# Four-layer graph network with routed expert feed-forwards and edge attention

A Trainium2 kernel in raw Bass, and a series of changes to it. Each change is traced through the code, then its result is given.

The node features stay in `X`, and each layer adds its result to them: edge sums, two kinds of edge attention, and feed-forwards whose tokens are routed to experts by `moe`. `build` only records instructions: each of the five queues keeps a list, and each recorded instruction, a `load` apart, returns a token that names a semaphore stream and a count in it. `emit`, run from `finish`, turns the tokens in `w` into `wait_ge` calls and skips any that the same queue has already waited for. Edge work runs over 415 tiles through `pipeline`, whose stages pass tiles through small rings of SBUF buffers and PSUM banks, with tokens kept in `Past` tables. Between phases `phase` makes every queue wait for the streams so far, except those in `but` and `apart`, and hands the regions `big` and `small` out again, from the positions in `keep` if it is given.

## The inputs

The reference program's inputs, by name, type and shape:

~~~text
x: float32 [3125, 256]
src: int32 [50000]
dst: int32 [50000]
edge_attr_256: float32 [50000, 256]
L0_gnn_W: float32 [256, 256]
L0_gnn_b: float32 [256]
L0_ffn_Wr: float32 [256, 8]
L0_ffn_W1s: float32 [256, 1024]
L0_ffn_b1s: float32 [1024]
L0_ffn_W2s: float32 [1024, 256]
L0_ffn_b2s: float32 [256]
L0_ffn_W1p: float32 [8, 256, 1024]
L0_ffn_b1p: float32 [8, 1024]
L0_ffn_W2p: float32 [8, 1024, 256]
L0_ffn_b2p: float32 [8, 256]
L1_gnn_W1: float32 [256, 512]
L1_gnn_b1: float32 [512]
L1_gnn_bn_gamma: float32 [512]
L1_gnn_bn_beta: float32 [512]
L1_gnn_W2: float32 [512, 256]
L1_gnn_b2: float32 [256]
L1_gnn_ln_w: float32 [256]
L1_gnn_ln_b: float32 [256]
L1_gnn_gn_w: float32 [256]
L1_gnn_gn_b: float32 [256]
L1_gnn_gn_ms: float32 [256]
L1_ffn_router_w: float32 [32, 256]
L1_ffn_router_b: float32 [32]
L1_ffn_W1: float32 [32, 256, 64]
L1_ffn_b1: float32 [32, 64]
L1_ffn_W2: float32 [32, 64, 256]
L1_ffn_b2: float32 [32, 256]
L2_gnn_W_s: float32 [256, 256]
L2_gnn_W_t: float32 [256, 256]
L2_gnn_W_attn: float32 [1, 256]
L2_gnn_W_fc: float32 [256, 256]
L2_gnn_b_fc: float32 [256]
L2_ffn_gate_w: float32 [256, 16]
L2_ffn_gate_b: float32 [16]
L2_ffn_w1: float32 [16, 256, 512]
L2_ffn_b1: float32 [16, 512]
L2_ffn_w2: float32 [16, 512, 256]
L2_ffn_b2: float32 [16, 256]
L2_ffn_gamma: float32 [256]
L2_ffn_beta: float32 [256]
L3_gnn_W: float32 [256, 256]
L3_gnn_attn_l: float32 [4, 64]
L3_gnn_attn_r: float32 [4, 64]
L3_ffn_W_fx: float32 [256, 512]
L3_ffn_b_fx: float32 [512]
L3_ffn_W_x: float32 [256, 512]
L3_ffn_b_x: float32 [512]
L3_ffn_W_slice: float32 [64, 64]
L3_ffn_b_slice: float32 [64]
L3_ffn_W_q: float32 [64, 64]
L3_ffn_W_k: float32 [64, 64]
L3_ffn_W_v: float32 [64, 64]
L3_ffn_W_out: float32 [512, 256]
L3_ffn_b_out: float32 [256]
L3_ffn_temperature: float32 [1, 8, 1, 1]
~~~

## The kernel

This version passes the check below. Parts that the changes do not touch are left out, as marked.

~~~python
from contextlib import ExitStack
import numpy as np
import concourse.bass as bass
import concourse.mybir as mybir
F32 = mybir.dt.float32
I32 = mybir.dt.int32
U32 = mybir.dt.uint32
BF16 = mybir.dt.bfloat16
ALU = mybir.AluOpType
ACT = mybir.ActivationFunctionType
AXX = mybir.AxisListType.X
N = 3125
D = 256
T = 25
PT = 125
NE = 50000
EC = 400
NTE = 415
EP = 416
BIG = 1.0e30
EPS = 1e-5
class Stream:
    def __init__(self, new_sem, step, limit):
        self.new_sem, self.step, self.limit = new_sem, step, limit
        self.n = 0
        self.at = []
    def next(self):
        if self.n % self.limit == 0:
            self.sem = self.new_sem()
        self.n += 1
        val = self.step * ((self.n - 1) % self.limit + 1)
        self.at.append((self.sem, val))
        return (self, self.n - 1)
class Queue:
    def __init__(self, prog, name, etype):
        self.prog, self.name, self.etype = prog, name, etype
        self.ops = []
        self.stream = prog.stream(1, 4000)
        self.pending = []
    def _add(self, fn, w, tok):
        waits = list(self.pending) + [x for x in w if x is not None]
        self.pending = []
        self.ops.append((fn, waits, tok))
        return tok
    def __call__(self, method, *args, w=(), **kw):
        def fn(eng):
            a = [x() if callable(x) else x for x in args]
            k = {n: (x() if callable(x) else x) for n, x in kw.items()}
            return bound(eng, method)(*a, **k)
        return self._add(fn, w, self.stream.next())
    def dma(self, stream, *args, w=(), indirect=False, **kw):
        def fn(eng):
            a = [x() if callable(x) else x for x in args]
            return eng.indirect_dma_start(*a, **kw) if indirect else eng.dma_start(*a, **kw)
        return self._add(fn, w, stream.next())
    def load(self, ap, hold, hi, w=()):
        nc = self.prog.nc
        def fn(eng):
            _, vals = nc.values_load_multi_w_load_instructions(
                ap, engines=(self.etype,), min_val=0, max_val=hi,
                skip_runtime_bounds_check_because="tile numbers are sums of comparisons, bounded by the shapes")
            hold[:] = list(vals)
            return None
        return self._add(fn, w, None)
    def emit(self, eng):
        seen = {}
        for fn, waits, tok in self.ops:
            need = {}
            for s, i in waits:
                if seen.get(s, -1) < i:
                    need[s] = max(need.get(s, -1), i)
            for s, i in need.items():
                seen[s] = i
                sem, val = s.at[i]
                eng.wait_ge(sem, val)
            ins = fn(eng)
            if tok is not None:
                s, i = tok
                ins.then_inc(s.at[i][0], s.step)
# ... lines 80 to 89 left out
class Prog:
    def __init__(self, nc, ctx):
# ... lines 92 to 95 left out
        E = mybir.EngineType
# ... lines 97 to 102 left out
    def new_sem(self):
        self.nsem += 1
        return self.ctx.enter_context(self.nc.semaphore(f"sem{self.nsem}"))
    def stream(self, step=16, limit=2000):
        s = Stream(self.new_sem, step, limit)
        self.streams.append(s)
        return s
    def barrier(self, but=()):
        last = [(s, s.n - 1) for s in self.streams if s.n and s not in but and s not in self.apart]
        for q in self.queues:
            q.pending += last
class Past(dict):
    def get(self, key, default=None):
        parts = key if isinstance(key, tuple) else (key,)
        k = min(x for x in parts if isinstance(x, int))
        return default if k < 0 else self[key]
def pipeline(n, stages):
    top = max(lag for lag, _ in stages)
    for i in range(n + top):
        for lag, fn in stages:
            if 0 <= i - lag < n:
                fn(i - lag)
def build(nc, a, out):
    ctx = ExitStack()
    with ctx:
        pr = Prog(nc, ctx)
        V, A, P, G, S = pr.V, pr.A, pr.P, pr.G, pr.S
        def sb(name, shape, dt=F32):
            return ctx.enter_context(nc.sbuf_tensor(name, shape, dt))
        def dram(name, shape, dt=F32):
            return nc.dram_tensor(name, shape, dt, kind="Internal").ap()
        bank = [ctx.enter_context(nc.psum_tensor(f"bank{i}", [128, 512], F32)) for i in range(8)]
        cst = sb("cst", [128, 512 + EP])
        ident = cst[:, 0:128]
        tri = cst[:, 128:256]
        ones = cst[:, 256:384]
# ... lines 139 to 143 left out
        X = sb("X", [PT, T * D])
# ... lines 145 to 161 left out
        WREG = 32768
        GREG = 6400
# ... lines 164 to 166 left out
        def W(cols, dt=F32):
            o = pos["w"]
            pos["w"] += cols
            assert pos["w"] <= WREG, pos
            x = big[:, o:o + cols]
            return x if dt is F32 else x.bitcast(dt)
        def g(cols, dt=F32):
            o = pos["g"]
            pos["g"] += cols
            assert pos["g"] <= GREG, pos
            x = small[:, o:o + cols]
            return x if dt is F32 else x.bitcast(dt)
        def phase(but=(), keep=None):
            pr.barrier(but)
            if keep is None:
                pos["w"] = pos["g"] = 0
            else:
                pos["w"], pos["g"] = keep
# ... lines 185 to 199 left out
        def xt(t):
            return X[:, t * D:(t + 1) * D]
        def loads(*pairs, w=()):
            toks = []
            for i, (dst, src) in enumerate(pairs):
                toks.append(S.dma(dl[i % 8], dst, src, w=list(w) + ([toks[i - 8]] if i >= 8 else [])))
            return toks
# ... lines 207 to 215 left out
        def ln_apply(t, o, w=(), src=None):
            return V("tensor_scalar", o, (src or xt)(t), mv[0:PT, 2 * t:2 * t + 1], rs[0:PT, t:t + 1],
                     ALU.subtract, ALU.mult, w=w)
        def group(val, n, C, TP, wt, al, outs=None, w=()):
            oh = al((n * C + 1) // 2, BF16)
            sc = al(n * C)
# ... lines 222 to 338 left out
        def scatter_src(count):
            for c in range(len(src_done), min(len(src_done) + count, EC)):
                src_done.append(G.dma(sctS[c % 4], out=recs, out_offset=bass.IndirectOffsetOnAxis(ap=rowS[:, c:c + 1], axis=0),
                                      in_=pkS[:, c:c + 1], in_offset=None, indirect=True,
                                      w=src_ready + ([src_done[c - 4]] if c >= 4 else [])))
        def idx(ix, k):
            return bass.IndirectOffsetOnAxis(ap=ix[:, k:k + 1], axis=0)
        class Flip:
            def __init__(self, banks, bufs):
                self.banks, self.bufs, self.n, self.free, self.bfree = banks, bufs, 0, {}, {}
# ... lines 349 to 360 left out
            def release(self, slot, toks):
                self.bfree[slot] = toks
        def load_offsets(q, wi, hold, k, hi, w):
            if k % 16 == 0:
                hold.append([])
                q.load(wi[0:1, k:min(k + 16, EP)], hold[-1], hi, w=w)
            return hold[k // 16], k % 16
        def edge_sum(table, acc, width, wi, step, w=(), msg=None, extra=None, ix=None):
            RG, RO, LAG = 8, 4, 3
# ... lines 370 to 373 left out
            def s_gather(k):
                tk["g", k] = G.dma(gat[k % RG], out=gb[k % RG], out_offset=None, in_=table, in_offset=idx(idxD, k),
                                   indirect=True, w=list(w) + [tk.get(("mm", k - RG))])
                if ix:
                    ix(k, tk)
# ... lines 379 to 388 left out
            def s_add(k):
                h, j = load_offsets(V, wi, vals, k, 24 * step, w)
                dst = lambda: acc[0:PT, bass.ds(h[j], width)]
                tk["add", k] = V("tensor_tensor", dst, dst, bank[k % 4][0:PT, 0:width], ALU.add,
                                 w=[tk["mm", k], tk.get(("add", k - 1))])
            pipeline(NTE, [(0, s_gather), (1, s_oh), (LAG, s_add)])
            return tk["add", NTE - 1]
        def out_tab(acc, w):
            return S.dma(dS, tabA.rearrange("(t p) d -> p t d", p=PT), acc[0:PT, 0:T * D].rearrange("p (t d) -> p t d", d=D), w=w)
        def xw(acc, mats, store, w=()):
            r = ln_stats()
            xn = [g(D) for _ in range(2)]
            fl = Flip([0, 1], [g(2 * 128) for _ in range(2)])
            fin = Past()
            for t in range(T):
                x = ln_apply(t, xn[t % 2][0:PT, :], w=[r] + fin.get((t - 2, "x"), []))
                o, y, slot = fl(xn[t % 2], PT, w=[x])
                ms = []
                for i, mat in enumerate(mats):
                    bi = 2 + 2 * i + t % 2
                    for c in range(2):
                        m = P("matmul", bank[bi][0:PT, 0:D], o[:, c, 0:PT], mat[:, c * D:(c + 1) * D], start=(c == 0), stop=(c == 1),
                              w=[y, fin.get((t - 2, i))] + list(w))
                    fin[t, i] = store(t, i, bank[bi][0:PT, 0:D], m, xn[t % 2][0:PT, :], x)
                    ms.append(m)
                fin[t, "x"] = [y] + [fin[t, i] for i in range(len(mats))]
                fl.release(slot, ms[-1:])
            return [fin[T - 1, i] for i in range(len(mats))]
# ... lines 417 to 420 left out
        def st0(t, i, ps, m, xn, x):
            return V("tensor_scalar", acc[0:PT, t * D:(t + 1) * D], ps, dis[0:PT, t:t + 1], None, ALU.mult, w=[m])
# ... lines 423 to 431 left out
        def moe(layer, E, K, F, NT, wkey, ecols, b1key, b2key, rkey, rbkey, shared=False, post=None, nsrc=0):
# ... lines 433 to 436 left out
            C = T * K
# ... lines 438 to 459 left out
            wt = g(64)
            wi1, wi2, tix = g(64, I32), g(64, I32), g(64, I32)
            si, ri = g(C, I32), g(C, I32)
            m8 = g(T * 8)
            i8 = g(T * 8, U32)
            keep = pos["w"], pos["g"]
            xn = [g(D) for _ in range(3)]
            fl = Flip([0, 1], [g(2 * 128) for _ in range(2)])
            lg = g(T * E)
            if shared:
                hsh = [g(8 * 128)]
                ysh = g(D)
            used, fin, hfree, yfree, mdone = Past(), Past(), None, None, None
            dxn = [pr.stream() for _ in range(3)]
            sh_banks = {}
            for t in range(T):
                x = ln_apply(t, xn[t % 3][0:PT, :], w=[r] + used.get(t - 3, []))
                q = S.dma(dxn[t % 3], tabA[t * PT:(t + 1) * PT, :], xn[t % 3][0:PT, :], w=[x])
                o, y, slot = fl(xn[t % 3], PT, w=[x])
                used[t] = [q, y]
                b = bank[2]
                for c in range(2):
                    m = P("matmul", b[0:PT, 0:E], o[:, c, 0:PT], rw[:, c * E:(c + 1) * E], start=(c == 0), stop=(c == 1),
                          w=[y, fin.get(t - 1)] + lr)
                lt = lg[0:PT, t * E:(t + 1) * E]
                fin[t] = V("tensor_tensor", lt, b[0:PT, 0:E], rb[0:PT, :], ALU.add, w=[m] + lr)
                mx = V("max", out=m8[0:PT, 8 * t:8 * t + 8], in_=lt, w=[fin[t]])
                mdone = V("max_index", out=i8[0:PT, 8 * t:8 * t + 8], in_max=m8[0:PT, 8 * t:8 * t + 8], in_values=lt, w=[mx])
# ... lines 488 to 532 left out
            for c in range(C):
                sc_d.append(G.dma(sct[c % 4], out=mtok[layer], out_offset=bass.IndirectOffsetOnAxis(ap=ri[0:PT, c:c + 1], axis=0),
                                  in_=tk_ap[:, c:c + 1], in_offset=None, indirect=True, w=[r_t] + ([sc_d[c - 4]] if c >= 4 else [])))
            lt_ = S.dma(dS, tix, mtok[layer].rearrange("(p k) f -> p (k f)", p=128), w=sc_d[-4:])
            tw = []
            pos["g"] = keep[1]
            pr.barrier(wst)
            wtk = [(s, s.n - 1) for s in wst]
            nh = (F + 511) // 512
            fw = min(F, 512)
            xg = [g(D) for _ in range(3)]
            xgT = [g(2 * 128) for _ in range(2)]
            hb = [g(fw) for _ in range(2 * nh)]
            hT = [g(nch * 128) for _ in range(1)]
            bsel = [g(8) for _ in range(2)]
            ysb = [g(D) for _ in range(2)]
            fl2 = Flip([0, 1], xgT)
            dy = [pr.stream() for _ in range(2)]
            tk = Past()
            pv, vv = [], []
            def s_g(k):
                scatter_src(nsrc)
                tk["g", k] = G.dma(gat[k % 3], out=xg[k % 3], out_offset=None, in_=tabA,
                                   in_offset=bass.IndirectOffsetOnAxis(ap=tix[:, k:k + 1], axis=0), indirect=True,
                                   w=[lt_, tk.get(("fl", k - 3))] + tw)
            def s_t(k):
                o, y, slot = fl2(xg[k % 3], 128, w=[tk["g", k]])
                tk["fl", k] = y
                tk["xT", k] = (o, y, slot)
            def s_1(k):
                o, y, slot = tk["xT", k]
                if k % 16 == 0:
                    pv.append([])
                    vv.append([])
                    P.load(wi1[0:1, k:k + 16], pv[-1], (E - 1) * ecols, w=[wi_t])
                    V.load(wi2[0:1, k:k + 16], vv[-1], (E - 1) * nch, w=[wi_t])
                ph, vh, j = pv[k // 16], vv[k // 16], k % 16
                bs = V("tensor_copy", bsel[k % 2][0:hc, 0:nch], lambda: b1[0:hc, bass.ds(vh[j], nch)], w=[tk.get(("act", k - 2))] + lr)
                tk["bs", k] = bs
                for hf in range(nh):
                    b = bank[2 + hf]
                    for c in range(2):
                        m = P("matmul", b[:, 0:fw], o[:, c, :], lambda c=c, hf=hf: big[:, bass.ds(ph[j] + (c * F + hf * 512), fw)],
                              start=(c == 0), stop=(c == 1), w=[y, tk.get(("hcp", hf, k - 1))] + wtk)
                    h = V("tensor_copy", hb[nh * (k % 2) + hf][:, 0:fw], b[:, 0:fw], w=[m, tk.get(("tr", hf, k - 2))])
                    tk["hcp", hf, k] = h
                fl2.release(slot, [m])
            def s_2(k):
                for hf in range(nh):
                    nb = min(4, nch)
                    b = bank[4 + hf]
                    for j in range(nb):
                        m = P("transpose", b[0:hc, j * 128:j * 128 + 128], hb[nh * (k % 2) + hf][:, j * hc:(j + 1) * hc], ident[:, :],
                              w=[tk["hcp", hf, k], tk.get(("actb", hf, k - 1))])
                    tk["tr", hf, k] = m
                    for j in range(nb):
                        f = 4 * hf + j
                        ac = A("activation", hT[0][0:hc, f * 128:(f + 1) * 128], b[0:hc, j * 128:j * 128 + 128],
                               ACT.Gelu if layer == 0 else ACT.Relu, bias=bsel[k % 2][0:hc, f:f + 1],
                               w=[m, tk["bs", k], tk.get(("y", k - 1))])
                    tk["actb", hf, k] = ac
                tk["act", k] = ac
                ph, j = pv[k // 16], k % 16
                b = bank[6 + k % 2]
                for f in range(nch):
                    m = P("matmul", b[:, 0:D], hT[0][0:hc, f * 128:(f + 1) * 128],
                          lambda f=f: big[0:hc, bass.ds(ph[j] + (w2off + f * D), D)], start=(f == 0), stop=(f == nch - 1),
                          w=[ac, tk.get(("cp", k - 2))])
                tk["y", k] = m
                cp = V("tensor_copy", ysb[k % 2], b[:, 0:D], w=[m, tk.get(("st", k - 2))])
                tk["cp", k] = cp
                tk["st", k] = S.dma(dy[k % 2], ytab[k * 128:(k + 1) * 128, :], ysb[k % 2], w=[cp])
# ... lines 605 to 647 left out
        def add_x(t, tp, x):
            return V("tensor_tensor", xt(t), xt(t), tp, ALU.add, w=[x])
        def relu_x(t, tp, x):
            return V("scalar_tensor_tensor", out=xt(t), in0=tp, scalar=0.0, in1=xt(t), op0=ALU.max, op1=ALU.add, w=[x])
        def finish():
            phase()
            S.dma(dS, out.rearrange("(t p) d -> p t d", p=PT), X[:, :].rearrange("p (t d) -> p t d", d=D))
            phase()
            S._add(lambda eng: eng.nop(), [], S.stream.next())
            block = ctx.enter_context(nc.Block())
            @block.vector
            def _(eng):
                V.emit(eng)
            @block.scalar
            def _(eng):
                A.emit(eng)
            @block.tensor
            def _(eng):
                P.emit(eng)
            @block.gpsimd
            def _(eng):
                G.emit(eng)
            @block.sync
            def _(eng):
                S.emit(eng)
        moe(0, 8, 2, 1024, 56, "L0_w", 4096, "L0_b1", "L0_b2", "L0_wr", "L0_br", shared=True, post=add_x, nsrc=8)
        phase()
        acc = W(T * D)
        h1 = W(4 * N)
        h2 = W(2 * N)
        ea = [g(D) for _ in range(6)]
        keep = pos["w"], pos["g"]
        r = ln_stats()
        for t in range(T):
            x = ln_apply(t, acc[0:PT, t * D:(t + 1) * D], w=[r])
        tt = out_tab(acc, [x])
        pr.barrier()
        def ea_gather(k, tk):
            tk["ea", k] = G.dma(gat2[k % 6], out=ea[k % 6], out_offset=None, in_=a["ea"], in_offset=idx(eidD, k), indirect=True,
                                w=[tk.get(("ea_u", k - 6))])
        def msg1(k, gb, gt, tk):
            x = V("tensor_tensor", gb, gb, ea[k % 6], ALU.add, w=[gt, tk["ea", k]])
            tk["ea_u", k] = x
            return A("activation", gb, gb, ACT.Relu, w=[x])
# ... lines 692 to 747 left out
        def vt(o, x, y, op, w):
            return V("tensor_tensor", o, x, y, op, w=[w])
        def all_mean(src, dst, w):
            p = V("tensor_reduce", s1[:, 0:1], src, AXX, ALU.add, w=[w])
            p = P("matmul", bank[6][:, 0:1], ones[:, :], s1[:, 0:1], start=True, stop=True, w=[p])
            return V("tensor_scalar", dst, bank[6][:, 0:1], 1.0 / D, None, ALU.mult, w=[p])
        def rsq(o, x, w):
            p = A("activation", o, x, ACT.Sqrt, bias=epsT[:, 0:1], w=[w])
            return V("reciprocal", o, o, w=[p])
# ... lines 757 to 783 left out
        tmp = [g(D) for _ in range(2)]
        free, un = Past(), Past()
        for t in range(T):
            b = bank[t % 2]
            for o in range(2):
                m = P("transpose", b[0:PT, o * 128:(o + 1) * 128], h2v[:, o, t * PT:(t + 1) * PT], ident[:, :], w=[x, free.get(t - 2)])
            y = ln_apply(t, tmp[t % 2][0:PT, :], w=[un.get(t - 2)])
            y = V("tensor_tensor", xt(t), xt(t), tmp[t % 2][0:PT, :], ALU.add, w=[y])
            un[t] = y
            free[t] = V("tensor_tensor", xt(t), xt(t), b[0:PT, 0:D], ALU.add, w=[y, m])
        moe(1, 32, 1, 64, 56, "L1f_w", 384, "L1f_b1", "L1f_b2", "L1f_wr", "L1f_br", post=relu_x, nsrc=4)
        phase()
        scatter_src(EC)
        DL = D + 1
        ps, pt_, acc = W(T * DL), W(T * DL), W(T * D)
        wi2 = [W(EP, I32), W(EP, I32)]
        wat8 = W(D)
        jk2 = W(D)
        Ecol, TM, TS, NM = W(EP), W(EP), W(EP), W(EP)
        Mw, Sw, nMw, rden = W(32), W(32), W(32), W(32)
        raw, lo = W(EP, I32), W(EP, I32)
        bigI = W(128)
        wat = W(D)
        keep = pos["w"], 0
        ms, mt = g(2 * D), g(2 * D)
        wl = loads((ms, a["L2_Ws"]), (mt, a["L2_Wt"]), (wat, a["L2_wa"]))
        ldS = S.dma(dS, raw, recs.rearrange("(p k) f -> p (k f)", p=128), w=[(q, q.n - 1) for q in sctS])
        V("tensor_scalar", idxS[:, :], raw, 7, None, ALU.logical_shift_right, w=[ldS])
        x = V("tensor_scalar", lo, raw, 127, None, ALU.bitwise_and, w=[ldS])
        V("tensor_copy", locS[:, :], lo, w=[x])
        V("tensor_scalar", bigI, ident, BIG, None, ALU.mult)
        x8 = V("tensor_scalar", wat8, wat, 0.8, None, ALU.mult, w=wl)
        x = None
        for q, f in ((0, wtS), (1, wtD)):
            x = V("tensor_scalar", Ecol, f[:, :], float(DL), None, ALU.mult, w=[x])
            x = V("tensor_copy", wi2[q], Ecol, w=[x])
        junk = [None]
        def st2(t, i, p, m, xn, x):
            o = (ps, pt_)[i][0:PT, t * DL:(t + 1) * DL]
            y = A("activation", o[:, 0:D], p, ACT.Copy, w=[m])
            junk[0] = V("scalar_tensor_tensor", out=jk2[0:PT, :], in0=o[:, 0:D], scalar=0.2, in1=wat[0:PT, :], op0=ALU.mult, op1=ALU.mult,
                        accum_out=o[:, D:DL], w=[y, junk[0]] + wl)
            return junk[0]
        r = xw(None, [ms, mt], st2, w=wl)
        S.dma(dS, tabT.rearrange("(t p) d -> p t d", p=PT), pt_[0:PT, :].rearrange("p (t d) -> p t d", d=DL), w=r)
        phase(keep=keep)
        gb = [g(DL) for _ in range(8)]
        oh = [g(128) for _ in range(4)]
        ohT = [g(128) for _ in range(2)]
        jk = g(D)
        dg = [g(128) for _ in range(2)]
        no = [g(128) for _ in range(2)]
        ek = [g(128) for _ in range(2)]
        tk, vals = Past(), []
        def pa_g(k):
            tk["g", k] = G.dma(gat[k % 8], out=gb[k % 8], out_offset=None, in_=tabT, in_offset=idx(idxS, k), indirect=True,
                               w=[tk.get(("z", k - 8))])
        def pa_1(k):
            o = V("tensor_scalar", oh[k % 4][:, 0:PT], iota[:, 0:PT], locS[:, k:k + 1], None, ALU.is_equal, w=[tk.get(("Z", k - 4))])
            tk["oh", k] = o
            t = P("transpose", bank[k % 2][0:PT, 0:128], oh[k % 4][:, 0:PT], ident[:, :], w=[o, tk.get(("oT", k - 2))])
            tk["oT", k] = A("activation", ohT[k % 2][0:PT, :], bank[k % 2][0:PT, 0:128], ACT.Copy, w=[t, tk.get(("z", k - 2))])
        def pa_2(k):
            h, j = load_offsets(P, wi2[0], vals, k, 24 * DL, [])
            b = bank[2 + k % 2]
            P("matmul", b[:, 0:DL], ohT[k % 2][0:PT, :], lambda: ps[0:PT, bass.ds(h[j], DL)], start=True, stop=False,
              w=[tk["oT", k], tk.get(("e", k - 2))])
            tk["z", k] = P("matmul", b[:, 0:DL], ident[:, :], gb[k % 8], start=False, stop=True, w=[tk["g", k]])
        def pa_3(k):
            z = bank[2 + k % 2]
            e = V("scalar_tensor_tensor", out=jk, in0=z[:, 0:D], scalar=0.0, in1=wat8, op0=ALU.max, op1=ALU.mult,
                  accum_out=Ecol[:, k:k + 1], w=[tk["z", k], tk.get(("e", k - 1))])
            e = V("tensor_tensor", Ecol[:, k:k + 1], Ecol[:, k:k + 1], z[:, D:DL], ALU.add, w=[e])
            tk["e", k] = e
            d = V("tensor_scalar", dg[k % 2], ident[:, :], Ecol[:, k:k + 1], None, ALU.mult, w=[e, tk.get(("Z", k - 2))])
            n_ = V("tensor_scalar", no[k % 2], iota[:, :], locS[:, k:k + 1], 1.0, ALU.is_equal, ALU.subtract, w=[tk.get(("Z", k - 2))])
            b = bank[4 + k % 2]
            P("matmul", b[0:PT, 0:128], oh[k % 4][:, 0:PT], dg[k % 2], start=True, stop=False, w=[d, tk.get(("ex", k - 2)), tk.get(("mx", k - 2))])
            m = P("matmul", b[0:PT, 0:128], no[k % 2][:, 0:PT], bigI, start=False, stop=True, w=[n_])
            tk["Z", k] = m
        def pa_4(k):
            b = bank[4 + k % 2]
            x = V("tensor_reduce", TM[0:PT, k:k + 1], b[0:PT, 0:128], AXX, ALU.max, w=[tk["Z", k]])
            tk["mx", k] = x
            x = V("tensor_scalar", NM[0:PT, k:k + 1], TM[0:PT, k:k + 1], -1.0, None, ALU.mult, w=[x])
            tk["ex", k] = A("activation", ek[k % 2][0:PT, :], b[0:PT, 0:128], ACT.Exp, bias=NM[0:PT, k:k + 1],
                            accum_out=TS[0:PT, k:k + 1], w=[x, tk["mx", k]])
        pipeline(NTE, [(0, pa_g), (1, pa_1), (2, pa_2), (3, pa_3), (4, pa_4)])
        phase(keep=keep)
        def combine(i, src, dst, w, pen, jnk):
            return V("tensor_tensor_reduce", out=jnk, in0=src, in1=pen, scale=1.0, scalar=-4.0 * BIG, op0=ALU.add, op1=ALU.max,
                     accum_out=dst, w=w)
        pen = [g(EP) for _ in range(2)]
        ex = [g(EP) for _ in range(2)]
        jk = g(EP)
        cs = Past()
        for i in range(T):
            p = pen[i % 2][0:PT, 0:NTE]
            x = V("tensor_scalar", p, wtS[0:PT, 0:NTE], float(i), None, ALU.is_equal, w=[cs.get(i - 2)])
            x = V("tensor_scalar", p, p, BIG, -BIG, ALU.mult, ALU.add, w=[x])
            x = combine(i, TM[0:PT, 0:NTE], Mw[0:PT, i:i + 1], [x], p, p)
            x = V("tensor_scalar", nMw[0:PT, i:i + 1], Mw[0:PT, i:i + 1], -1.0, None, ALU.mult, w=[x])
            x = A("activation", ex[i % 2][0:PT, 0:NTE], p, ACT.Exp, bias=nMw[0:PT, i:i + 1], w=[x, cs.get((i - 2, "s"))])
            cs[i] = x
            cs[i, "s"] = V("tensor_tensor_reduce", out=jk[0:PT, 0:NTE], in0=ex[i % 2][0:PT, 0:NTE], in1=TS[0:PT, 0:NTE], scale=1.0,
                           scalar=0.0, op0=ALU.mult, op1=ALU.add, accum_out=Sw[0:PT, i:i + 1], w=[x, cs.get((i - 1, "s"))])
        x = V("tensor_scalar", Sw[0:PT, 0:T], Sw[0:PT, 0:T], 1e-30, None, ALU.max, w=[cs[T - 1, "s"]])
        rd = V("reciprocal", rden[0:PT, 0:T], Sw[0:PT, 0:T], w=[x])
        row = [g(2 * D + 2) for _ in range(3)]
        dr = [pr.stream() for _ in range(3)]
        un = Past()
        for t in range(T):
            o = row[t % 3][0:PT, :]
            x = ln_apply(t, o[:, DL:DL + D], w=[un.get(t - 3)])
            y = V("tensor_scalar", o[:, DL:DL + D], o[:, DL:DL + D], rden[0:PT, t:t + 1], None, ALU.mult, w=[x, rd])
            y2 = V("tensor_copy", o[:, DL + D:DL + D + 1], nMw[0:PT, t:t + 1], w=[un.get(t - 3)])
            y3 = V("tensor_copy", o[:, 0:DL], ps[0:PT, t * DL:(t + 1) * DL], w=[un.get(t - 3)])
            un[t] = S.dma(dr[t % 3], tabB[t * PT:(t + 1) * PT, :], o, w=[y, y2, y3])
        V("memset", acc[0:PT, :], 0.0)
        phase(keep=keep)
        RB = 6
# ... lines 905 to 911 left out
        def pb_g(k):
            tk["g", k] = G.dma(gat[k % RB], out=gb[k % RB], out_offset=None, in_=tabB, in_offset=idx(idxD, k), indirect=True,
                               w=[tk.get(("mm", k - RB))])
        def pb_1(k):
            o = V("tensor_scalar", oh[k % 2][:, 0:PT], iota[:, 0:PT], locD[:, k:k + 1], None, ALU.is_equal, w=[tk.get(("t", k - 2))])
            t = P("transpose", bank[k % 2][0:PT, 0:128], oh[k % 2][:, 0:PT], ident[:, :], w=[o, tk.get(("oT", k - 2))])
            tk["t", k] = t
            tk["oT", k] = A("activation", ohT[k % 2][0:PT, :], bank[k % 2][0:PT, 0:128], ACT.Copy, w=[t, tk.get(("z", k - 2))])
        def pb_2(k):
            h, j = load_offsets(P, wi2[1], vals, k, 24 * DL, [])
            b = bank[2 + k % 2]
            P("matmul", b[:, 0:DL], ohT[k % 2][0:PT, :], lambda: pt_[0:PT, bass.ds(h[j], DL)], start=True, stop=False,
              w=[tk["oT", k], tk.get(("e", k - 2))])
            tk["z", k] = P("matmul", b[:, 0:DL], ident[:, :], gb[k % RB][:, 0:DL], start=False, stop=True, w=[tk["g", k]])
        def pb_3(k):
            s = sc[k % 2]
            z = bank[2 + k % 2]
            e = V("scalar_tensor_tensor", out=jk, in0=z[:, 0:D], scalar=0.0, in1=wat8, op0=ALU.max, op1=ALU.mult,
                  accum_out=s[:, 0:1], w=[tk["z", k], tk.get(("al", k - 2)), tk.get(("e", k - 1))])
            e = V("tensor_tensor", s[:, 0:1], s[:, 0:1], z[:, D:DL], ALU.add, w=[e])
            tk["e", k] = e
            y = V("tensor_scalar", s[:, 1:2], s[:, 0:1], gb[k % RB][:, DL + D:DL + D + 1], 0.0, ALU.add, ALU.min, w=[e, tk["g", k]])
            tk["al", k] = A("activation", s[:, 2:3], s[:, 1:2], ACT.Exp, w=[y, tk.get(("oh2", k - 2))])
        def pb_4(k):
            o = V("tensor_scalar", oh2[k % 2][:, 0:PT], iota[:, 0:PT], locD[:, k:k + 1], sc[k % 2][:, 2:3], ALU.is_equal, ALU.mult,
                  w=[tk["al", k], tk.get(("mm", k - 2))])
            tk["oh2", k] = o
            tk["mm", k] = P("matmul", bank[4 + k % 2][0:PT, 0:D], oh2[k % 2][:, 0:PT], gb[k % RB][:, DL:DL + D], start=True, stop=True,
                            w=[o, tk["g", k], tk.get(("add", k - 2))])
        def pb_5(k):
            h, j = load_offsets(V, wiD, vals2, k, 24 * D, [])
            dst = lambda acc=acc: acc[0:PT, bass.ds(h[j], D)]
            tk["add", k] = V("tensor_tensor", dst, dst, bank[4 + k % 2][0:PT, 0:D], ALU.add, w=[tk["mm", k], tk.get(("add", k - 1))])
        pipeline(NTE, [(0, pb_g), (1, pb_1), (2, pb_2), (3, pb_3), (4, pb_4), (5, pb_5)])
        phase(keep=keep)
        mf = g(2 * D)
        wl = loads((mf, a["L2_Wf"]), (wb[:, :], a["L2_bf"]))
        fl = Flip([0, 1], [g(2 * 128) for _ in range(2)])
        free = Past()
        for t in range(T):
            x = V("tensor_tensor", xt(t), xt(t), wb[0:PT, :], ALU.add, w=wl)
            o, y, slot = fl(acc[:, t * D:(t + 1) * D], PT)
            b = bank[2 + t % 2]
            for c in range(2):
                m = P("matmul", b[0:PT, 0:D], o[:, c, 0:PT], mf[:, c * D:(c + 1) * D], start=(c == 0), stop=(c == 1), w=[y, free.get(t - 2)] + wl)
            fl.release(slot, [m])
            free[t] = V("tensor_tensor", xt(t), xt(t), b[0:PT, 0:D], ALU.add, w=[m, x])
        ycol = []
        def keep_y(t, tp, x):
            if not ycol:
                ycol.append(W(T * D))
            o = ycol[0][0:PT, t * D:(t + 1) * D]
            y = ln_apply(t, o)
            return V("tensor_tensor", o, o, tp, ALU.add, w=[x, y])
        moe(2, 16, 2, 512, 64, "L2f_w", 2048, "L2f_b1", "L2f_b2", "L2f_wr", "L2f_br", post=keep_y)
        pr.barrier()
        gam, bet = W(D), W(D)
        wl = loads((gam, a["L2f_gam"]), (bet, a["L2f_bet"]))
        ysrc = lambda t: ycol[0][0:PT, t * D:(t + 1) * D]
        r = ln_stats(src=ysrc)
        for t in range(T):
            x = ln_apply(t, ysrc(t), w=[r], src=ysrc)
            x = V("tensor_tensor", ysrc(t), ysrc(t), gam[0:PT, :], ALU.mult, w=[x] + wl)
            x = V("tensor_tensor", ysrc(t), ysrc(t), bet[0:PT, :], ALU.add, w=[x])
            V("tensor_tensor", xt(t), xt(t), ysrc(t), ALU.add, w=[x])
        phase()
        AW = D + 4
        acc = W(T * AW)
        ft = W(T * D)
        a12 = W(T * 8)
        am = W(T * 8)
        A1 = W(EP * 4)
        TM3 = W(EP * 4)
        AME = W(EP * 8)
        EX = W(EP * 4)
        M3 = W(T * 4)
        wi8, wiA = W(EP, I32), W(EP, I32)
        tf = W(EP)
# ... lines 990 to 1001 left out
        def st3(t, i, p, m, xn, x):
            return A("activation", ft[0:PT, t * D:(t + 1) * D], p, ACT.Copy, w=[m])
        r = xw(None, [ml], st3, w=wl)
        tt = out_tab(ft, r)
        pr_ = [g(D) for _ in range(2)]
        un = None
        for t in range(T):
            for s in range(2):
                x = V("tensor_tensor", pr_[s][0:PT, :], ft[0:PT, t * D:(t + 1) * D], wat2[0:PT, s * D:(s + 1) * D], ALU.mult, w=r + wl)
                un = V("tensor_reduce", a12[0:PT, t * 8 + 4 * s:t * 8 + 4 * s + 4], pr_[s][0:PT, :].rearrange("p (h c) -> p h c", h=4),
                       AXX, ALU.add, w=[x])
        a12v = a12.rearrange("p (t c) -> p t c", c=8)
        tC = S.dma(dl[5], tabC.rearrange("(t p) c -> p t c", p=PT), a12v[0:PT, :, 0:4], w=[un])
        phase(keep=keep)
        oh = [g(128) for _ in range(2)]
        no = [g(128) for _ in range(2)]
        dg = [g(512) for _ in range(2)]
        tk = Past()
        def p1_g(k):
            tk["g", k] = G.dma(gat[k % 8], out=A1[:, 4 * k:4 * k + 4], out_offset=None, in_=tabC, in_offset=idx(idxD, k), indirect=True,
                               w=[tk.get(("g", k - 8))])
        def p1_1(k):
            o = V("tensor_scalar", oh[k % 2][:, 0:PT], iota[:, 0:PT], locD[:, k:k + 1], None, ALU.is_equal, w=[tk.get(("Z", k - 2))])
            n_ = V("tensor_scalar", no[k % 2][:, 0:PT], iota[:, 0:PT], locD[:, k:k + 1], 1.0, ALU.is_equal, ALU.subtract, w=[tk.get(("Z", k - 2))])
            for h in range(4):
                d = V("tensor_scalar", dg[k % 2][:, h * 128:(h + 1) * 128], ident[:, :], A1[:, 4 * k + h:4 * k + h + 1], None, ALU.mult,
                      w=[tk["g", k], tk.get(("Z", k - 2))])
            b = bank[k % 4]
            P("matmul", b[0:PT, :], oh[k % 2][:, 0:PT], dg[k % 2], start=True, stop=False, w=[o, d, tk.get(("mx", k - 4))])
            tk["Z", k] = P("matmul", b[0:PT, :], no[k % 2][:, 0:PT], bigI4, start=False, stop=True, w=[n_])
        def p1_2(k):
            tk["mx", k] = V("tensor_reduce", TM3[0:PT, 4 * k:4 * k + 4], bank[k % 4][0:PT, :].rearrange("p (h e) -> p h e", h=4), AXX, ALU.max,
                            w=[tk["Z", k]])
        pipeline(NTE, [(0, p1_g), (2, p1_1), (3, p1_2)])
        phase(keep=keep)
        pen = [g(EP) for _ in range(2)]
        jk = g(EP)
        TM3v = TM3.rearrange("p (k h) -> p k h", h=4)
        x = None
        for i in range(T):
            p = pen[i % 2][0:PT, 0:NTE]
            x = V("tensor_scalar", p, wtD[0:PT, 0:NTE], float(i), None, ALU.is_equal, w=[x])
            y = V("tensor_scalar", p, p, BIG, -BIG, ALU.mult, ALU.add, w=[x])
            for h in range(4):
                x = combine(i, TM3v[0:PT, 0:NTE, h], M3[0:PT, 4 * i + h:4 * i + h + 1], [y, x], p, jk[0:PT, 0:NTE])
        amv = am.rearrange("p (t c) -> p t c", c=8)
        M3v = M3.rearrange("p (t h) -> p t h", h=4)
        t1 = g(T * 4)
        t1v = t1.rearrange("p (t h) -> p t h", h=4)
        y = V("tensor_copy", amv[0:PT, :, 0:4], a12v[0:PT, :, 4:8])
        x = V("tensor_tensor", t1v[0:PT], M3v[0:PT], a12v[0:PT, :, 4:8], ALU.add, w=[x])
        x = V("scalar_tensor_tensor", out=amv[0:PT, :, 4:8], in0=t1v[0:PT], scalar=0.2, in1=t1v[0:PT], op0=ALU.mult, op1=ALU.max, w=[x])
        phase(keep=keep)
        oh = [g(128) for _ in range(2)]
        ohT = [g(128) for _ in range(2)]
        tk, vals = Past(), []
        GB = 32
        def p2_1(k):
            o = V("tensor_scalar", oh[k % 2][:, 0:PT], iota[:, 0:PT], locD[:, k:k + 1], None, ALU.is_equal, w=[tk.get(("t", k - 2))])
            t = P("transpose", bank[k % 2][0:PT, 0:128], oh[k % 2][:, 0:PT], ident[:, :], w=[o, tk.get(("oT", k - 2))])
            tk["t", k] = t
            tk["oT", k] = A("activation", ohT[k % 2][0:PT, :], bank[k % 2][0:PT, 0:128], ACT.Copy, w=[t, tk.get(("m", k - 2))])
        def p2_2(k):
            h, j = load_offsets(P, wi8, vals, k, 24 * 8, [])
            gi = k // GB
            tk["m", k] = P("matmul", bank[2 + gi % 2][:, 8 * (k % GB):8 * (k % GB) + 8], ohT[k % 2][0:PT, :],
                           lambda: am[0:PT, bass.ds(h[j], 8)], start=True, stop=True, w=[tk["oT", k], tk.get(("c", gi - 2))])
            if k % GB == GB - 1 or k == NTE - 1:
                n_ = k % GB + 1
                tk["c", gi] = V("tensor_copy", AME[:, gi * GB * 8:gi * GB * 8 + 8 * n_], bank[2 + gi % 2][:, 0:8 * n_], w=[tk["m", k]])
# ... lines 1072 to 1083 left out
        def msg3(k, gb, gt, tk):
            v = gb.rearrange("p (h c) -> p h c", h=4)
            return V("tensor_tensor", v, v, EX[:, 4 * k:4 * k + 4].unsqueeze(2).broadcast_to([128, 4, 64]), ALU.mult, w=[gt])
        last = edge_sum(tabA, acc, AW, wiA, AW, msg=msg3, extra=lambda k: EX[:, 4 * k:4 * k + 4])
        phase(keep=keep)
        dn = g(T * 4)
        e1 = [g(D) for _ in range(2)]
        accv = acc[0:PT, :].rearrange("p (t c) -> p t c", c=AW)
        dnv = dn[0:PT, :].rearrange("p (t h) -> p t h", h=4)
        x = V("tensor_scalar", dnv, accv[:, :, D:AW], 1e-30, None, ALU.max)
        rd = V("reciprocal", dn[0:PT, :], dn[0:PT, :], w=[x])
        un = Past()
        for t in range(T):
            o = accv[:, t, 0:D]
            ov = o.rearrange("p (h c) -> p h c", h=4)
            x = V("tensor_tensor", ov, ov, dnv[:, t, :].unsqueeze(2).broadcast_to([PT, 4, 64]), ALU.mult, w=[rd])
            q = e1[t % 2][0:PT, :]
            y = V("tensor_scalar", q, o, 0.0, None, ALU.min, w=[x, un.get(t - 2)])
            y = A("activation", q, q, ACT.Exp, w=[y])
            x = V("scalar_tensor_tensor", out=o, in0=o, scalar=0.0, in1=q, op0=ALU.max, op1=ALU.add, w=[x, y])
            un[t] = x
            V("scalar_tensor_tensor", out=xt(t), in0=o, scalar=-1.0, in1=xt(t), op0=ALU.add, op1=ALU.add, w=[x])
        phase()
        sw = W(T * 512)
        wx = W(1024)
        wf = W(1024)
        wo = W(8 * D)
        wsl = W(128)
        bx = W(4)
# ... lines 1113 to 1115 left out
        wq, wk, wv = W(64), W(64), W(64)
        wl = loads((wx, a["L3_wx"]), (wf, a["L3_wf"]), (wo[0:64, :], a["L3_wo"]), (wsl, a["L3_wsl"]), (bx, a["L3_bx"]),
                   (bf, a["L3_bf"]), (bs, a["L3_bs"]), (tmpr, a["L3_temp"]), (wq[0:64, :], a["L3_wq"]), (wk[0:64, :], a["L3_wk"]),
                   (wv[0:64, :], a["L3_wv"]), (wb[:, :], a["L3_bo"]))
# ... lines 1120 to 1244 left out
def layouts(i):
    c = np.ascontiguousarray
    f = {k: np.asarray(v) for k, v in i.items()}
    def rows(m):
        return c(m.reshape(-1, 128, m.shape[-1]).transpose(1, 0, 2).reshape(128, -1))
    def bc(v):
        return c(np.broadcast_to(v.reshape(1, -1), (128, v.size)))
    def col(v):
        return c(v.reshape(-1, 128).T)
    def experts(w1, w2):
        E_, F_ = w1.shape[0], w1.shape[2]
# ... lines 1256 to 1261 left out
    def b1(b):
        E_, F_ = b.shape
        hc = min(128, F_)
        return c(b.reshape(E_, F_ // hc, hc).transpose(2, 0, 1).reshape(hc, -1))
# ... lines 1266 to 1272 left out
    return {
# ... lines 1274 to 1291 left out
        "L3_wx": rows(f["L3_ffn_W_x"]), "L3_wf": rows(f["L3_ffn_W_fx"]),
        "L3_wo": c(f["L3_ffn_W_out"].reshape(8, 64, D).transpose(1, 0, 2).reshape(64, -1)),
        "L3_wsl": sl, "L3_bx": col(f["L3_ffn_b_x"]), "L3_bf": bc(f["L3_ffn_b_fx"]), "L3_bs": bc(np.tile(f["L3_ffn_b_slice"], 8)),
        "L3_temp": bc(f["L3_ffn_temperature"]), "L3_wq": f["L3_ffn_W_q"], "L3_wk": f["L3_ffn_W_k"], "L3_wv": f["L3_ffn_W_v"],
        "L3_bo": bc(f["L3_ffn_b_out"]),
    }
def kernel(**inputs):
    import concourse.bacc as bacc
    from concourse.bass_utils import run_bass_kernel_spmd
    nc = bacc.Bacc("TRN2", target_bir_lowering=False, num_devices=1)
    arrays, args = {}, {}
    for name, v in layouts(inputs).items():
        arrays[f"in_{name}"] = np.ascontiguousarray(v)
        args[name] = nc.dram_tensor(f"in_{name}", v.shape, mybir.dt.from_np(v.dtype), kind="ExternalInput").ap()
    o = nc.dram_tensor("out_x", (N, D), F32, kind="ExternalOutput").ap()
    build(nc, args, o)
    r = run_bass_kernel_spmd(nc, [arrays], core_ids=[0])
    return r.results[0]["out_x"]
~~~

## The check

Each version is built for the chip and then run in the instruction-level simulator with its race detector on. The run must end, and the outputs must be finite and agree with the reference within bounds. A version can fail by a data race (a PSUM bank conflict among them), a semaphore race, a deadlock, NaN or inf, wrong values, a read of memory that it has not written, or a refusal by the build. The simulator fills memory that was never written with NaN and refuses most reads of bytes that still belong to an earlier tile.

## Change 1, to the kernel above

~~~diff
--- before.py
+++ after.py
@@ -886,7 +886,7 @@
             x = A("activation", ex[i % 2][0:PT, 0:NTE], p, ACT.Exp, bias=nMw[0:PT, i:i + 1], w=[x, cs.get((i - 2, "s"))])
             cs[i] = x
             cs[i, "s"] = V("tensor_tensor_reduce", out=jk[0:PT, 0:NTE], in0=ex[i % 2][0:PT, 0:NTE], in1=TS[0:PT, 0:NTE], scale=1.0,
-                           scalar=0.0, op0=ALU.mult, op1=ALU.add, accum_out=Sw[0:PT, i:i + 1], w=[x, cs.get((i - 1, "s"))])
+                           scalar=0.0, op0=ALU.mult, op1=ALU.add, accum_out=Sw[0:PT, i:i + 1], w=[x])
         x = V("tensor_scalar", Sw[0:PT, 0:T], Sw[0:PT, 0:T], 1e-30, None, ALU.max, w=[cs[T - 1, "s"]])
         rd = V("reciprocal", rden[0:PT, 0:T], Sw[0:PT, 0:T], w=[x])
         row = [g(2 * D + 2) for _ in range(3)]
@@ -927,7 +927,7 @@
             s = sc[k % 2]
             z = bank[2 + k % 2]
             e = V("scalar_tensor_tensor", out=jk, in0=z[:, 0:D], scalar=0.0, in1=wat8, op0=ALU.max, op1=ALU.mult,
-                  accum_out=s[:, 0:1], w=[tk["z", k], tk.get(("al", k - 2)), tk.get(("e", k - 1))])
+                  accum_out=s[:, 0:1], w=[tk["z", k], tk.get(("al", k - 2))])
             e = V("tensor_tensor", s[:, 0:1], s[:, 0:1], z[:, D:DL], ALU.add, w=[e])
             tk["e", k] = e
             y = V("tensor_scalar", s[:, 1:2], s[:, 0:1], gb[k % RB][:, DL + D:DL + D + 1], 0.0, ALU.add, ALU.min, w=[e, tk["g", k]])
~~~

The change removes two waits: the one on `cs.get((i - 1, "s"))` before the reduction that writes `Sw`, and the one on `tk.get(("e", k - 1))` before the first instruction of `pb_3`. Two things are to be checked: whether each reduction's write to `jk` starts only after the previous reduction's has finished, and whether `pb_3`'s write to its `jk` for tile k follows that for k - 1.

On `V`, each of the 25 passes records five instructions: `is_equal`, the `tensor_scalar` with `BIG`, `combine`, the write of `nMw`, and the reduction. The second waits on the token of `is_equal`. Every `V` instruction adds 1 to the queue's stream, and the reduction of pass i - 1 is counted immediately before `is_equal` of pass i. The waited count cannot be reached until that reduction has signalled. The reduction of pass i stands three instructions further on, so its write to `jk` follows the earlier one. `Sw` gets a separate column per pass.

In `pb_3` the first instruction writes `jk` and returns `e`. The next one, the `tensor_tensor` on `s[:, 0:1]`, carries `w=[e]`. `pipeline` records `pb_3` of k - 1 one trip before `pb_3` of k, so `V` stands at that wait until the write of k - 1 has finished, and only then reaches tile k. The slot `sc[k % 2]` keeps its own guard, `tk.get(("al", k - 2))`. Both orders are carried by waits that remain.

Verdict: it passes the check.

Result: the version passed the check.

## Change 2, to the kernel above

~~~diff
--- before.py
+++ after.py
@@ -852,7 +852,7 @@
         def pa_3(k):
             z = bank[2 + k % 2]
             e = V("scalar_tensor_tensor", out=jk, in0=z[:, 0:D], scalar=0.0, in1=wat8, op0=ALU.max, op1=ALU.mult,
-                  accum_out=Ecol[:, k:k + 1], w=[tk["z", k], tk.get(("e", k - 1))])
+                  accum_out=Ecol[:, k:k + 1], w=[tk["z", k]])
             e = V("tensor_tensor", Ecol[:, k:k + 1], Ecol[:, k:k + 1], z[:, D:DL], ALU.add, w=[e])
             tk["e", k] = e
             d = V("tensor_scalar", dg[k % 2], ident[:, :], Ecol[:, k:k + 1], None, ALU.mult, w=[e, tk.get(("Z", k - 2))])
~~~

The change removes the wait on `tk.get(("e", k - 1))` from the first Vector instruction of `pa_3`, leaving only the wait on `tk["z", k]`. Two things are to be checked: whether the write to the shared `jk` for tile k starts only after the write for tile k - 1 has finished, and whether `pa_2` refills `bank[2 + k % 2]` only after both reads of `z` have finished.

The first Vector instruction of `pa_3` writes `jk` and `Ecol[:, k:k + 1]` and returns `e`. The next one, the `tensor_tensor` on the same column, carries `w=[e]`. The Trainium skill's page "VectorE: DVE Perf Modes" says that the drain between two Vector instructions is no data-visibility fence, so a semaphore wait or an explicit drain has to do the ordering. `pipeline` records `pa_3` of k - 1 one trip before `pa_3` of k, both on `V`. The queue stays at `w=[e]` of tile k - 1 until that write to `jk` has signalled, and tile k's write comes after it. The `Ecol` columns differ for all 415 tiles.

`z` is bank 2 or 3 by parity. The first instruction reads `z[:, 0:D]`, the second `z[:, D:DL]`, and `tk["e", k]` is the second's token. Since the second waited for the first, that token covers both reads. The matmul with `start=True` in `pa_2` waits on `tk.get(("e", k - 2))`, the previous tile of the same bank, recorded one trip earlier. The refill follows both reads.

Verdict: it passes the check.

Result: the version passed the check.

## Change 3, to the kernel above

~~~diff
--- before.py
+++ after.py
@@ -1016,7 +1016,7 @@
         oh = [g(128) for _ in range(2)]
         no = [g(128) for _ in range(2)]
         dg = [g(512) for _ in range(2)]
-        tk = Past()
+        tk = {}
         def p1_g(k):
             tk["g", k] = G.dma(gat[k % 8], out=A1[:, 4 * k:4 * k + 4], out_offset=None, in_=tabC, in_offset=idx(idxD, k), indirect=True,
                                w=[tk.get(("g", k - 8))])
@@ -1037,13 +1037,12 @@
         pen = [g(EP) for _ in range(2)]
         jk = g(EP)
         TM3v = TM3.rearrange("p (k h) -> p k h", h=4)
-        x = None
         for i in range(T):
             p = pen[i % 2][0:PT, 0:NTE]
-            x = V("tensor_scalar", p, wtD[0:PT, 0:NTE], float(i), None, ALU.is_equal, w=[x])
+            x = V("tensor_scalar", p, wtD[0:PT, 0:NTE], float(i), None, ALU.is_equal)
             y = V("tensor_scalar", p, p, BIG, -BIG, ALU.mult, ALU.add, w=[x])
             for h in range(4):
-                x = combine(i, TM3v[0:PT, 0:NTE, h], M3[0:PT, 4 * i + h:4 * i + h + 1], [y, x], p, jk[0:PT, 0:NTE])
+                x = combine(i, TM3v[0:PT, 0:NTE, h], M3[0:PT, 4 * i + h:4 * i + h + 1], [y], p, jk[0:PT, 0:NTE])
         amv = am.rearrange("p (t c) -> p t c", c=8)
         M3v = M3.rearrange("p (t h) -> p t h", h=4)
         t1 = g(T * 4)
@@ -1054,7 +1053,7 @@
         phase(keep=keep)
         oh = [g(128) for _ in range(2)]
         ohT = [g(128) for _ in range(2)]
-        tk, vals = Past(), []
+        tk, vals = {}, []
         GB = 32
         def p2_1(k):
             o = V("tensor_scalar", oh[k % 2][:, 0:PT], iota[:, 0:PT], locD[:, k:k + 1], None, ALU.is_equal, w=[tk.get(("t", k - 2))])
@@ -1092,7 +1091,7 @@
         dnv = dn[0:PT, :].rearrange("p (t h) -> p t h", h=4)
         x = V("tensor_scalar", dnv, accv[:, :, D:AW], 1e-30, None, ALU.max)
         rd = V("reciprocal", dn[0:PT, :], dn[0:PT, :], w=[x])
-        un = Past()
+        un = {}
         for t in range(T):
             o = accv[:, t, 0:D]
             ov = o.rearrange("p (h c) -> p h c", h=4)
~~~

The change makes three `Past` tables plain dictionaries and, in the loop that fills `M3`, removes the wait before `is_equal` and the wait between successive `combine` calls. Two things are to be checked: whether `pen[i % 2]` is rewritten only after the `combine` calls of pass i - 2 have read it, and whether the four `combine` writes to `jk` in one pass are ordered.

In pass i - 1 the `tensor_scalar` with `BIG` still has `w=[x]`, the token of that pass's `is_equal`. Each `V` instruction adds 1 to the stream, and the four `combine` calls of pass i - 2 are counted before that `is_equal`. When `V` gets past this wait they have finished, and `is_equal` of pass i comes later on the queue. The rewrite of `pen[i % 2]` is ordered. The plain dictionaries return the same tokens too, since `Past` raised on any missing non-negative index.

The four `combine` calls of one pass all write `jk[0:PT, 0:NTE]`, 415 columns, and each lists only `[y]`. For h = 0 `emit` issues the wait for `y`. For h = 1 `seen` already holds that count, so no wait is issued. `V` is then synchronized only through `y`, and the write of h = 0 is the instruction after it. In pass 0, h = 1 overwrites `jk` with nothing ordering it behind h = 0.

No printed line reads this `jk`, and each call has its own `M3` column, so no value is taken from the contested bytes; the race detector still refuses the two unordered writes.

Verdict: it fails with a data race.

Result: the version failed with a data race.

~~~text
RaceCondition: Single-core race (core 0)
WRITE(small) without proper synchronization with prior op WRITE(small) which is DVE instruction #14148, but this WRITE is only synchronized with DVE instructions through #14147.
Prior Instruction I-35454 : DVE TENSOR_TENSOR_REDUCE_ADD_MAX wait:S[sem68]>=2097 out=[dt.float32@small_set+832:[[6400, 125], [1, 415]], dt.float32@big_set+21620:[[32768, 125], [1, 1]]] in=[dt.float32@big_set+14964:[[32768, 125], [4, 415]], dt.float32@small_set:[[6400, 125], [1, 415]], -4000000000000000000000000000000, 1] isa_opcode=174 verify=True op_name=TENSOR_TENSOR_REDUCE_ADD_MAX rd1_en=True subdim=0 shape=CustomDveShape.TTSS imm2=0.0 row=1 perf_max=0 stateful=False 
[cut]
~~~
